# A change to a kernel

A Trainium2 kernel in raw Bass. Each change is traced through the code before it is run; then its result is given, and at the end why.

## The inputs

From the reference program:

~~~python
kernel_name = 'mk_pixart_resid_d4_seqx_r8_2682c3'
~~~

The reference program's inputs, by name, type and shape:

~~~text
x: float32 [2, 512, 128]
ctx_1024: float32 [2, 77, 128]
cond_1024: float32 [2, 128]
mask_BxS_bf0: bool [2, 512]
mask_BxS2_bf0: bool [2, 77]
L0_xcond_W_att: float32 [256, 128]
L0_xcond_V_att: float32 [128, 1]
L0_xcond_Wi: float32 [256, 384]
L0_xcond_Uh: float32 [128, 384]
L0_xcond_b: float32 [384]
L0_ffn_ws1: float32 [128, 128]
L0_ffn_bs1: float32 [128]
L0_ffn_ws2: float32 [128, 128]
L0_ffn_bs2: float32 [128]
L0_ffn_We1: float32 [31, 128, 128]
L0_ffn_Be1: float32 [31, 128]
L0_ffn_We2: float32 [31, 128, 128]
L0_ffn_Be2: float32 [31, 128]
L0_ffn_Wr: float32 [128, 31]
L0_ffn_br: float32 [31]
L1_xcond_n1_w: float32 [6, 256, 128]
L1_xcond_n1_b: float32 [6, 256]
L1_xcond_n2_w: float32 [6, 256, 128]
L1_xcond_n2_b: float32 [6, 256]
L1_xcond_n3_w: float32 [6, 256, 128]
L1_xcond_n3_b: float32 [6, 256]
L1_xcond_qkv_w: float32 [6, 384, 128]
L1_xcond_so_w: float32 [6, 128, 128]
L1_xcond_cq_w: float32 [6, 128, 128]
L1_xcond_ck_w: float32 [6, 128, 128]
L1_xcond_cv_w: float32 [6, 128, 128]
L1_xcond_co_w: float32 [6, 128, 128]
L1_xcond_f1_w: float32 [6, 512, 128]
L1_xcond_f1_b: float32 [6, 512]
L1_xcond_f2_w: float32 [6, 128, 512]
L1_xcond_f2_b: float32 [6, 128]
L1_ffn_w1: float32 [512, 128]
L1_ffn_b1: float32 [512]
L1_ffn_w2: float32 [128, 512]
L1_ffn_b2: float32 [128]
L2_xcond_q_mu: float32 [1, 1, 128]
L2_xcond_q_logsig: float32 [1, 1, 128]
L2_xcond_lnkv_g: float32 [128]
L2_xcond_lnkv_b: float32 [128]
L2_xcond_lnq_g: float32 [128]
L2_xcond_lnq_b: float32 [128]
L2_xcond_lnm_g: float32 [128]
L2_xcond_lnm_b: float32 [128]
L2_xcond_lnp_g: float32 [128]
L2_xcond_lnp_b: float32 [128]
L2_xcond_wk: float32 [128, 128]
L2_xcond_bk: float32 [128]
L2_xcond_wv: float32 [128, 128]
L2_xcond_bv: float32 [128]
L2_xcond_wq: float32 [128, 128]
L2_xcond_bq: float32 [128]
L2_xcond_wu: float32 [128, 128]
L2_xcond_bu: float32 [128]
L2_xcond_w1: float32 [128, 128]
L2_xcond_b1: float32 [128]
L2_xcond_w2: float32 [128, 128]
L2_xcond_b2: float32 [128]
L2_ffn_gate_w: float32 [128, 64]
L2_ffn_shared_gate_w: float32 [128, 1]
L2_ffn_shared_gate_up_w: float32 [128, 512]
L2_ffn_shared_down_w: float32 [256, 128]
L2_ffn_expert_gate_up_w: float32 [64, 128, 128]
L2_ffn_expert_down_w: float32 [64, 64, 128]
L3_xcond_attn1_wq: float32 [128, 1024]
L3_xcond_attn1_wk: float32 [128, 1024]
L3_xcond_attn1_wv: float32 [128, 1024]
L3_xcond_attn1_wo: float32 [1024, 128]
L3_xcond_attn1_bo: float32 [128]
L3_xcond_attn2_wq: float32 [128, 1024]
L3_xcond_attn2_wk: float32 [128, 1024]
L3_xcond_attn2_wv: float32 [128, 1024]
L3_xcond_attn2_wo: float32 [1024, 128]
L3_xcond_attn2_bo: float32 [128]
L3_xcond_ff_w1: float32 [128, 1024]
L3_xcond_ff_b1: float32 [1024]
L3_xcond_ff_w2: float32 [512, 128]
L3_xcond_ff_b2: float32 [128]
L3_xcond_norm1_w: float32 [128, 256]
L3_xcond_norm1_b: float32 [256]
L3_xcond_norm2_w: float32 [128, 256]
L3_xcond_norm2_b: float32 [256]
L3_xcond_norm3_w: float32 [128, 256]
L3_xcond_norm3_b: float32 [256]
L3_ffn_gate_w: float32 [8, 128]
L3_ffn_gate_b: float32 [8]
L3_ffn_w1: float32 [8, 128, 512]
L3_ffn_b1: float32 [8, 512]
L3_ffn_w2: float32 [8, 512, 128]
L3_ffn_b2: float32 [8, 128]
~~~

## The kernel

This version passes the check below. Parts that the changes do not touch are left out, as marked.

~~~python
import math
from collections import namedtuple
from contextlib import ExitStack, contextmanager
import numpy as np
import concourse.bass as bass
from concourse import mybir
F32 = mybir.dt.float32
BF16 = mybir.dt.bfloat16
U8 = mybir.dt.uint8
ALU = mybir.AluOpType
ACT = mybir.ActivationFunctionType
AX = mybir.AxisListType
P = 128
B, T, D = 2, 512, 128
NT = B * T // P
# ... lines 16 to 22 stand in the diff
         ("cos", T), ("sin", T), ("tri", 128), ("ones", 128),
         ("wr2", 65), ("wr3", 8), ("b2x3", 128)]
OWN = [("n1", 256), ("n2", 256), ("n3", 256), ("nb1", 2), ("nb2", 2), ("nb3", 2),
       ("q", 128), ("qs", 128), ("k", 128), ("ks", 128), ("v", 128), ("so", 512)]
LAYER = [("f1b", 4),
         ("cq", 128), ("cqs", 128), ("ck", 128), ("cks", 128), ("cv", 128), ("co", 512), ("f1", 512), ("f2", 512)]
SLOT = [("q_mu", 1), ("q_ls", 1), ("lnkv_g", 1), ("lnkv_b", 1), ("lnq_g", 1), ("lnq_b", 1), ("lnm_g", 1),
        ("lnm_b", 1), ("bk", 1), ("bv", 1), ("bq", 1), ("b1", 1),
        ("wk", 128), ("wv", 128), ("wq", 128), ("wu", 128), ("w1", 128), ("w2", 128)]
CROSS3 = [("nw1", 256), ("nw2", 256), ("nw3", 256), ("nb1", 2), ("nb2", 2), ("nb3", 2), ("fb1", 8),
          ("fw1", 1024), ("fw2", 512)]
ROWS = [("br0", 31), ("f_b1", 512), ("f_b2", 128), ("bu", 128), ("s_b2", 128), ("lnp_g", 128), ("lnp_b", 128),
        ("xcls", 256), ("bo1", 128), ("bo2", 128), ("ffb2", 128), ("gb3", 8), ("l1f2b", 6 * 128)]
def offsets(layout):
    out, at = {}, 0
    for name, n in layout:
        out[name] = (at, n)
        at += n
    return out, at
def part(tile, layout, name):
# ... lines 43 to 45 left out
def stage(nc, names):
    with ExitStack() as ctx:
        sems = namedtuple("Semaphores", names)(*[ctx.enter_context(nc.semaphore(nc.get_next_instruction_name() + n))
                                                 for n in names.split()])
        with nc.Block() as block:
            yield block, sems
        for sem in sems:
            nc.gpsimd.sem_clear(sem)
        nc.all_engine_barrier()
# ... lines 55 to 58 left out
def layer_norm(nc, k, src, outT, scale=None, shift=None, keep=None, loads=None, loaded=None):
    xh = keep if keep is not None else k.xh
    with stage(nc, "stats aggr var rstd norm turned done") as (block, s):
        @block.vector
        def _(e):
# ... lines 64 to 75 left out
            for i in range(NT):
                if i % TPB == 0:
                    e.wait_ge(s.rstd, i // TPB + 1)
                e.tensor_scalar(xh[:, i, :], src[:, i, :], k.mv[:, i, 0:1], k.rstd[:, i:i + 1],
                                ALU.subtract, ALU.mult).then_inc(s.norm, 1)
# ... lines 81 to 83 left out
        def _(e):
            for b in range(B):
                half = slice(TPB * b, TPB * (b + 1))
                e.wait_ge(s.var, b + 1)
                e.tensor_tensor(k.rstd[:, half], k.var[:, half], k.mhalf[:, half], ALU.pow).then_inc(s.rstd, 1)
# ... lines 89 to 94 left out
        def _(e):
            for b in range(B):
                e.wait_ge(s.turned, TPB * (b + 1))
                dst = outT[:, b * T:(b + 1) * T]
                if scale is None:
                    e.activation(dst, k.ps[:, b, :], ACT.Copy).then_inc(s.done, 1)
                else:
                    e.activation(dst, k.ps[:, b, :], ACT.Identity, scale=scale[b], bias=shift[b]).then_inc(s.done, 1)
def add_tokens(nc, k, acc, tileT):
    with stage(nc, "turned added") as (block, s):
# ... lines 105 to 114 left out
def modulation(nc, k, w, bias, out, loaded=None):
    with stage(nc, "made done") as (block, s):
        @block.tensor
        def _(e):
            if loaded:
                e.wait_ge(*loaded)
            for n in range(3):
                for c in range(2):
                    mm = e.matmul(k.ps[:, 0, 4 * n + 2 * c:4 * n + 2 * c + 2], w[n][:, c * P:(c + 1) * P], k.condT,
                                  start=(n == 0 and c == 0), stop=True, skip_group_check=True)
            mm.then_inc(s.made, 1)
        @block.vector
        def _(e):
            e.wait_ge(s.made, 1)
            for n in range(3):
                for c in range(2):
                    e.tensor_scalar(out[:, n, c, :], k.ps[:, 0, 4 * n + 2 * c:4 * n + 2 * c + 2], bias[n][:, c:c + 1],
                                    1.0 - c, ALU.add, ALU.add).then_inc(s.done, 1)
def recurrence(nc, k, small, nT, hist):
    g_ = lambda n: part(small, SMALL, n)
    w_h, w_e, v_rep, encT = g_("w_att_h"), g_("w_att_e"), g_("v_rep"), g_("ctxT")
    wi_x, wi_c, uh = g_("wi_x"), g_("wi_c"), g_("uh")
    with ExitStack() as ctx:
        zeros = sbuf(ctx, nc, "zeros", [P, T], BF16)
        gx = sbuf(ctx, nc, "gx", [P, T, 3, B])
        encw = sbuf(ctx, nc, "encw", [P, 3, B, S])
        uh_h = sbuf(ctx, nc, "uh_h", [P, P])
        tanh_s = sbuf(ctx, nc, "tanh_s", [P, B, S])
        expo = sbuf(ctx, nc, "expo", [P, B, S])
        junk = sbuf(ctx, nc, "junk", [P, 8, S])
        z_prod = sbuf(ctx, nc, "z_prod", [P, B, S])
# ... lines 146 to 152 stand in the diff
            @block.tensor
            def _(e):
                for g in range(3):
                    for b in range(B):
                        e.matmul(k.ps[:, 2 * g + b, :], wi_x[:, g * P:(g + 1) * P], nT[:, b * T:(b + 1) * T],
                                 start=True, stop=True).then_inc(s.made, 1)
                for g in range(3):
                    mm = e.matmul(k.ps[:, 6, g * B * S:(g + 1) * B * S], wi_c[:, g * P:(g + 1) * P], encT,
                                  start=(g == 0), stop=True, skip_group_check=True)
                mm.then_inc(s.made, 1)
            @block.vector
            def _(e):
                e.memset(zeros[:], 0.0).then_inc(s.halved, 1)
                e.tensor_scalar(uh_h[:], uh[:, H * P:(H + 1) * P], 0.5, None, ALU.mult).then_inc(s.halved, 1)
            @block.scalar
            def _(e):
                for g in range(3):
                    for b in range(B):
                        e.wait_ge(s.made, 2 * g + b + 1)
                        e.activation(gx[:, 0:T, g, b], k.ps[:, 2 * g + b, :], ACT.Identity,
# ... lines 173 to 247 stand in the diff
                    e.tensor_copy(hist[:, b:b + 1, 0], g_("h0")[:, b:b + 1]).then_inc(s.h_ready, 1)
                def gate(g, b):
# ... lines 250 to 286 stand in the diff
    W = wr.shape[1]
    with ExitStack() as ctx:
        lg = sbuf(ctx, nc, "lg", [P, NT, W])
        pr = sbuf(ctx, nc, "pr", [P, NT, E])
        mask = sbuf(ctx, nc, "mask", [P, NT, E])
        keep = sbuf(ctx, nc, "keep", [P, NT, E])
        best = sbuf(ctx, nc, "best", [P, NT, 8])
        red = sbuf(ctx, nc, "red", [P, 4, NT])
        wide = lambda v: v.unsqueeze(2).to_broadcast([P, NT, E])
        psl = k.ps[:, 0:2, 0:TPB * W].rearrange("p b (i w) -> p b i w", w=W)
        psp = k.ps[:, 2:4, 0:TPB * E].rearrange("p b (i w) -> p b i w", w=E)
        n_mask = 4 + 3 + NT + 1
        with stage(nc, "logits step exps counts") as (block, s):
            @block.tensor
            def _(e):
                for i in range(NT):
                    mm = e.matmul(psl[:, i // TPB, i % TPB, :], nT[:, i * P:(i + 1) * P], wr, start=(i % TPB == 0),
                                  stop=True, skip_group_check=True)
                mm.then_inc(s.logits, 1)
                if capacity is not None:
                    e.wait_ge(s.step, n_mask)
                    for i in range(NT):
                        for j in range(i + 1):
                            mm = e.matmul(psp[:, i // TPB, i % TPB, :], k.tri if j == i else k.ones, mask[:, j, :],
                                          start=(i % TPB == 0 and j == 0), stop=(j == i), skip_group_check=True)
# ... lines 312 to 317 left out
            def _(e):
# ... lines 319 to 325 left out
                if bias is not None:
                    for b in range(B):
                        link(e.tensor_tensor(lgb[:, b], psl[:, b], bias.unsqueeze(1).to_broadcast([P, TPB, W]), ALU.add))
# ... lines 329 to 332 left out
                if gate_col is not None:
                    e.tensor_scalar(lg[:, :, E:W], lg[:, :, E:W], -1.0, None, ALU.mult)
# ... lines 335 to 337 left out
                link(e.reciprocal(red[:, 2, :], red[:, 1, :]))
                link(e.tensor_tensor(pr[:], lg[:, :, 0:E], wide(red[:, 2, :]), ALU.mult))
                for i in range(NT):
                    link(e.max(best[:, i, :], pr[:, i, :]))
                link(e.tensor_tensor(mask[:], pr[:], best[:, :, top - 1:top].to_broadcast([P, NT, E]), ALU.is_ge))
                link(e.tensor_tensor(gates[:, 0:NT, 0:E], pr[:], mask[:], ALU.mult))
                if normed:
                    link(e.tensor_reduce(red[:, 3, :], best[:, :, 0:top], AX.X, ALU.add))
                    link(e.reciprocal(red[:, 0, :], red[:, 3, :]))
                    link(e.tensor_tensor(gates[:, 0:NT, 0:E], gates[:, 0:NT, 0:E], wide(red[:, 0, :]), ALU.mult))
                if capacity is not None:
# ... lines 349 to 352 left out
                    link(e.tensor_tensor(gates[:, 0:NT, 0:E], gates[:, 0:NT, 0:E], keep[:], ALU.mult))
                if gate_col is not None:
                    link(e.tensor_scalar(lg[:, :, E:W], lg[:, :, E:W], 1.0, None, ALU.add))
                    link(e.reciprocal(lg[:, :, E:W], lg[:, :, E:W]))
                    a, n = gate_col
                    link(e.tensor_copy(gates[:, 0:NT, a:a + n], lg[:, :, E:W].to_broadcast([P, NT, n])))
NE = 32
EU = 4
def experts(nc, k, nT, acc, gates, blocks, b2x, func):
    with ExitStack() as ctx:
# ... lines 363 to 368 left out
        with stage(nc, "turned gt biased summed up act down " + " ".join(f"load{u}" for u in range(EU))) as (block, s):
# ... lines 370 to 380 left out
            def _(e):
# ... lines 382 to 384 left out
                for i in range(NT):
                    mm = e.matmul(tile(down[1], i), gT[:, i * P:(i + 1) * P], b2x, start=(i % TPB == 0), stop=True,
                                  skip_group_check=True)
                mm.then_inc(s.biased, 1)
                with e.Fori(0, NE // EU) as turn:
                    n = turn * EU
                    for u in range(EU):
# ... lines 392 to 396 left out
                        if v == 1:
                            for x in (u - 1, u):
                                for b in range(B):
                                    e.wait_ge(s.act, 2 * n + 2 * x + b + 1)
                                    e.wait_ge(s.summed, 8 * n + (8 * x + 4 * b - 4 if x else 4 * b + 1))
                                    for i in range(TPB * b, TPB * (b + 1)):
                                        mm = e.matmul(tile(down[x % 2], i), hid[x % 2][:, i * P:(i + 1) * P],
                                                      w[x][:, P:2 * P], start=(i % TPB == 0), stop=True, skip_group_check=True)
                                    mm.then_inc(s.down, 1)
            @block.scalar
            def _(e):
                for b in range(B):
                    e.wait_ge(s.turned, TPB * (b + 1))
                    e.activation(gT[:, b * T:(b + 1) * T], down[0][0:NE, b, :], ACT.Copy).then_inc(s.gt, 1)
                with e.Fori(0, NE // EU) as turn:
                    n = turn * EU
                    for u in range(EU):
                        v = u % 2
                        for b in range(B):
                            e.wait_ge(s.up, 2 * n + 2 * u + b + 1)
                            e.activation(hid[v][:, b * T:(b + 1) * T], up[v][:, b, :], func,
                                         bias=w[u][:, 2 * P:2 * P + 1]).then_inc(s.act, 1)
            @block.vector
            def _(e):
# ... lines 421 to 423 left out
                with e.Fori(0, NE // EU) as turn:
                    n = turn * EU
                    for u in range(EU):
                        for i in range(NT):
# ... lines 428 to 430 left out
                            e.scalar_tensor_tensor(acc[:, i, :], tile(down[u % 2], i), gates[:, i, bass.ds(n + u, 1)],
                                                   acc[:, i, :], ALU.mult, ALU.add).then_inc(s.summed, 1)
NPAIR = 34
GU = 4
def gated_experts(nc, k, nT, acc, gates, blocks):
    with ExitStack() as ctx:
# ... lines 437 to 440 left out
        gate, up = k.ps[:, 0:2, :], k.ps[:, 2:4, :]
# ... lines 442 to 449 left out
        with stage(nc, "gate up act hidden down summed " + " ".join(f"load{u}" for u in range(GU))) as (block, s):
# ... lines 451 to 463 left out
            def _(e):
                def hidden(n, u, before):
                    e.wait_ge(load[u], (n - u) * (16 // GU) + 16)
                    for b in range(B):
                        if before:
                            e.wait_ge(s.act, 2 * n + (b - 1))
                        e.matmul(gate[:, b, :], w[u][:, 0:P], nT[:, b * T:(b + 1) * T], start=True, stop=True).then_inc(s.gate, 1)
# ... lines 471 to 473 left out
                def pair(n, u, following):
                    if following:
                        hidden(n + 1, (u + 1) % GU, True)
                    for b in range(B):
                        e.wait_ge(s.hidden, 2 * n + (b + 1))
                        e.wait_ge(s.summed, 16 * n + (8 * b + 8))
                        for i in range(TPB * b, TPB * (b + 1)):
                            for x in range(2):
                                mm = e.matmul(tile(down[x], i), hid[u % 2][64 * x:64 * x + 64, i * P:(i + 1) * P],
                                              w[u][64 * x:64 * x + 64, 2 * P:3 * P], start=(i % TPB == 0), stop=True,
                                              skip_group_check=True)
# ... lines 485 to 488 left out
            def _(e):
                def silu(n, before):
                    for b in range(B):
                        e.wait_ge(s.gate, 2 * n + (b + 1))
                        if before:
                            e.wait_ge(s.hidden, 2 * n + (b - 1))
                        e.activation(sil[:, b * T:(b + 1) * T], gate[:, b, :], ACT.Silu).then_inc(s.act, 1)
# ... lines 496 to 498 left out
            def _(e):
                def hidden(n, v):
                    for b in range(B):
                        e.wait_ge(s.act, 2 * n + (b + 1))
                        e.wait_ge(s.up, 2 * n + (b + 1))
                        e.tensor_tensor(hid[v][:, b * T:(b + 1) * T], sil[:, b * T:(b + 1) * T], up[:, b, :],
                                        ALU.mult).then_inc(s.hidden, 1)
                def pair(n, u, following):
                    if following:
                        hidden(n + 1, (u + 1) % 2)
                    for b in range(B):
                        e.wait_ge(s.down, 2 * n + (b + 1))
                        for x in range(2):
                            for i in range(TPB * b, TPB * (b + 1)):
                                e.wait_ge(s.summed, 16 * n + (8 * b + 4 * x + i % TPB + (13 if x else 5)))
                                column = 2 * n + x
                                e.scalar_tensor_tensor(acc[:, i, :], tile(down[x], i),
                                                       gates[:, i, column:column + 1] if isinstance(n, int) else
                                                       gates[:, i, bass.ds(column, 1)],
                                                       acc[:, i, :], ALU.mult, ALU.add).then_inc(s.summed, 1)
# ... lines 519 to 522 left out
HG = 4
# ... lines 524 to 530 left out
def rotate(e, dst, x_ps, xs_ps, cos, sin, tmp, step, base):
    e.tensor_tensor(tmp, xs_ps, sin, ALU.mult).then_inc(step, 1)
    e.tensor_tensor(dst, x_ps, cos, ALU.mult).then_inc(step, 1)
    e.wait_ge(step, base + 2)
    return e.tensor_tensor(dst, dst, tmp, ALU.add)
def project_rotated(nc, k, jobs, vjob, parts_dram):
    with ExitStack() as ctx:
# ... lines 538 to 540 left out
        todo = [(n, w, ws, src, c, m) for n, (w, ws, src, cols, _, _) in enumerate(jobs) for c, m in cols]
        wv, vparts = vjob
        with stage(nc, "made rots rotated high rest middle last stored0 stored1 stored2 stored3 sent vmade vkept") as (block, s):
            @block.tensor
            def _(e):
                for n, (_, w, ws, src, c, m) in enumerate(todo):
# ... lines 547 to 550 left out
                for n, (srcT, rows, _) in enumerate(vparts):
# ... lines 552 to 555 left out
            def _(e):
# ... lines 557 to 562 left out
                for n, (j, _, _, _, c, m) in enumerate(todo):
# ... lines 564 to 573 left out
            def _(e):
                def middle_part(n):
                    j, _, _, _, c, m = todo[n]
                    e.wait_ge(s.rest, n + 1)
                    e.activation(part3[j][:, 1, c:c + m], flat[j][:, c:c + m], ACT.Copy).then_inc(s.middle, 1)
                for n, (j, _, _, _, c, m) in enumerate(todo):
                    e.wait_ge(s.rotated, n + 1)
                    e.activation(part3[j][:, 0, c:c + m], flat[j][:, c:c + m], ACT.Copy).then_inc(s.high, 1)
# ... lines 582 to 584 left out
                for n, (_, rows, dst) in enumerate(vparts):
                    e.wait_ge(s.vmade, n + 1)
                    e.activation(dst, k.ps[0:rows, 4 + n % 4, 0:P].rearrange("p (h c) -> p h c", c=8),
                                 ACT.Copy).then_inc(s.vkept, 1)
            @block.gpsimd
            def _(e):
                for n, (j, _, _, _, c, m) in enumerate(todo):
# ... lines 592 to 595 left out
            def _(e):
                stored = [s.stored0, s.stored1, s.stored2, s.stored3]
                def spread(n):
                    j, _, _, _, c, m = todo[n]
                    e.wait_ge(stored[n], 16)
                    for row, which in enumerate(jobs[j][5]):
# ... lines 602 to 611 left out
def attend(nc, k, qS, kS, keys, V, out, scale, max_dram, ahead):
    units = [(b, g) for b in range(B) for g in range(HG)]
    NU = len(units)
# ... lines 615 to 619 left out
    bank = lambda at: at % 4 if at < begin else at % 2
    with ExitStack() as ctx:
# ... lines 622 to 625 left out
        with stage(nc, "mps mred high split turned mrow stored0 stored1 sc prob av kept " + " ".join(f"sent{m}" for m in range(NU))) as (block, s):
            sent = [s.sent0, s.sent1, s.sent2, s.sent3, s.sent4, s.sent5, s.sent6, s.sent7]
            @block.tensor
            def _(e):
                def max_scores(m, i, heads=range(4)):
                    b, g = units[m]
                    k0 = keys[b][0][0]
                    for j in heads:
# ... lines 634 to 638 left out
                        mm = e.matmul(k.ps[:, bank(at), c:c + NK], qS[0:ROWS_QK, h, b * T + i * P:b * T + (i + 1) * P],
                                      kS[0:ROWS_QK, h, k0:k0 + NK], start=(per == 4 or j == 0), stop=True,
                                      skip_group_check=True)
# ... lines 642 to 668 left out
                for t, (n, x) in enumerate(steps):
# ... lines 670 to 679 left out
                    for p in range(2):
                        if t:
                            e.wait_ge(s.prob, 2 * t - 1 + p)
                        for j in (2 * p, 2 * p + 1):
                            mm = e.matmul(k.ps[0:cnt, 2 + j, :], kS[0:ROWS_ALL, 4 * g + j, k0:k0 + cnt],
                                          qS[0:ROWS_ALL, 4 * g + j, b * T:(b + 1) * T], start=True, stop=True,
                                          skip_group_check=True)
# ... lines 687 to 696 left out
            def _(e):
                def keep_max(m):
# ... lines 699 to 701 left out
                    e.activation(mrow[:, m % ahead, :], k.psb[0:8, 7, 0:T], ACT.Copy).then_inc(s.mrow, 1)
                def keep_out(n):
                    b, g = units[n]
                    e.wait_ge(s.av, nk * (n + 1))
                    e.activation(out[:, g, b * T:(b + 1) * T], k.ps[:, 6, :], ACT.Copy).then_inc(s.kept, 1)
                for m in range(ahead):
                    keep_max(m)
                for t, (n, x) in enumerate(steps):
                    cnt = keys[units[n][0]][x][1]
                    for p in range(2):
# ... lines 712 to 714 left out
                        e.activation(prob[0:cnt, t % 2, 2 * p:2 * p + 2, :], k.ps[0:cnt, 2 + 2 * p:4 + 2 * p, :], ACT.Exp,
                                     scale=scale).then_inc(s.prob, 1)
# ... lines 717 to 756 left out
def project_heads(nc, k, w, out, acc):
    units = [(b, g) for b in range(B) for g in range(HG)]
    with ExitStack() as ctx:
        inv = sbuf(ctx, nc, "inv", [P, B, T])
        pair = sbuf(ctx, nc, "pair", [P, B, T])
        o = lambda g, b: out[:, g, b * T:(b + 1) * T]
        with stage(nc, "pair first both floor inv wide scaled made summed") as (block, s):
            @block.gpsimd
            def _(e):
                for b in range(B):
                    e.tensor_tensor(pair[:, b, :], o(2, b), o(3, b), ALU.add).then_inc(s.pair, 1)
                e.tensor_tensor(inv[:, 1, :], o(0, 1), o(1, 1), ALU.add).then_inc(s.pair, 1)
                e.wait_ge(s.pair, 3)
                e.tensor_tensor(inv[:, 1, :], inv[:, 1, :], pair[:, 1, :], ALU.add).then_inc(s.pair, 1)
            @block.tensor
            def _(e):
                for n, (b, g) in enumerate(units):
                    e.wait_ge(s.inv, b + 1)
# ... lines 775 to 786 left out
            def _(e):
                e.tensor_tensor(inv[:, 0, :], o(0, 0), o(1, 0), ALU.add).then_inc(s.first, 1)
                e.wait_ge(s.first, 1)
                e.wait_ge(s.pair, 1)
                e.tensor_tensor(inv[:, 0, :], inv[:, 0, :], pair[:, 0, :], ALU.add).then_inc(s.both, 1)
                for b in range(B):
# ... lines 793 to 796 left out
                    e.tensor_scalar(inv[:, b, :], inv[:, b, :], 1e-30, None, ALU.max).then_inc(s.floor, 1)
                    e.wait_ge(s.floor, b + 1)
                    e.reciprocal(inv[:, b, :], inv[:, b, :]).then_inc(s.inv, 1)
                for n, (b, g) in enumerate(units):
                    e.wait_ge(s.wide, n + 1)
                    e.tensor_tensor(o(g, b), o(g, b), k.ps[:, n % 6, :], ALU.mult).then_inc(s.scaled, 1)
# ... lines 803 to 806 left out
def project_out(nc, k, w, src, acc, rows=None):
    n_c = len(w)
    with stage(nc, "made summed") as (block, s):
# ... lines 810 to 818 left out
        def _(e):
# ... lines 820 to 823 left out
            if rows is not None:
                for b in range(B):
                    a = acc[:, TPB * b:TPB * (b + 1), :]
                    e.wait_ge(s.summed, b + 1)
                    e.tensor_tensor(a, a, rows.unsqueeze(1).to_broadcast([P, TPB, D]), ALU.add).then_inc(s.summed, 1)
def hidden_layer(nc, k, w, bias, nT, out, func, loads=None):
    units = [(c, b) for c in range(len(w)) for b in range(B)]
    with stage(nc, "made kept") as (block, s):
# ... lines 832 to 840 left out
        def _(e):
            for n, (c, b) in enumerate(units):
                e.wait_ge(s.made, n + 1)
                e.activation(out[c][:, b * T:(b + 1) * T], k.ps[:, n % 8, :], func, bias=bias[c]).then_inc(s.kept, 1)
def transformer(nc, k, small, z, ctxT, own_dram, layers, masks, rows, sel_dram):
    with ExitStack() as ctx:
# ... lines 847 to 863 left out
        W = lambda n: part(own, OWN, n) if n in offsets(OWN)[0] else part(w, LAYER, n)
        with stage(nc, "load filled zeroed ones bias sent") as (block, s):
            @block.sync
            def _(e):
# ... lines 868 to 870 left out
                e.wait_ge(s.bias, 1)
                e.wait_ge(s.filled, 4)
                for dst, row in ((kS, mrow[:, 0:B * T]), (cS, mrow[:, B * T:])):
                    e.dma_start(dst[ROW_MASK:ROW_MASK + 1, :, :],
                                row.unsqueeze(1).to_broadcast([1, NH, row.shape[1]])).then_inc(s.sent, 16)
# ... lines 876 to 886 left out
            def _(e):
                e.activation(identb[:], k.ident, ACT.Copy).then_inc(s.ones, 1)
            @block.vector
            def _(e):
# ... lines 891 to 896 left out
                e.tensor_scalar(mrow[:], m8[:], -1e30, None, ALU.mult).then_inc(s.bias, 1)
# ... lines 898 to 905 left out
        with nc.Fori(0, 6) as layer:
            def start_rest(e):
                e.dma_start(w[:], layers[layer]).then_inc(w_in, 16)
                e.dma_start(f2b[:], rows[layer].to_broadcast([P, D])).then_inc(w_in, 16)
# ... lines 910 to 948 left out
def quantized_net(nc, k, x, w1T, w2T, rows):
    b1, b2 = part(rows, ROWS, "f_b1"), part(rows, ROWS, "f_b2")
    with ExitStack() as ctx:
# ... lines 952 to 971 left out
        with stage(nc, "load abs total step") as (block, s):
# ... lines 973 to 977 left out
            def _(e):
                e.wait_ge(s.abs, 2)
                e.matmul(k.ps[:, 0, 0:2], k.ones, wsum[:], start=True, stop=True).then_inc(s.total, 1)
            @block.vector
            def _(e):
# ... lines 983 to 991 left out
                e.wait_ge(s.total, 1)
# ... lines 993 to 998 left out
        def quantize(src, dst, width, n):
            with stage(nc, "sq maxed eps rstd amax step norm") as (block, s):
                @block.scalar
                def _(e):
                    for i in range(NT):
                        if i:
                            e.wait_ge(s.sq, i)
                        e.activation(sq[:, 0:width], src[:, i, :], ACT.Square, accum_out=ms[:, i:i + 1]).then_inc(s.sq, 1)
# ... lines 1007 to 1011 left out
                def _(e):
# ... lines 1013 to 1018 left out
                    e.tensor_scalar(k.var[:], ms[:], 1.0 / width, EPS, ALU.mult, ALU.add).then_inc(s.eps, 1)
                    e.wait_ge(s.rstd, 1)
                    for i in range(NT):
                        e.tensor_scalar(src[:, i, :], src[:, i, :], k.rstd[:, i:i + 1], None, ALU.mult).then_inc(s.norm, 1)
# ... lines 1023 to 1028 left out
                    for i in range(NT):
                        e.tensor_scalar(src[:, i, :], src[:, i, :], sc[:, i:i + 1], ROUND, ALU.mult, ALU.add).then_inc(s.norm, 1)
# ... lines 1031 to 1038 left out
        with stage(nc, "turned kept made scaled biased act") as (block, s):
# ... lines 1040 to 1050 left out
            def _(e):
                for b in range(B):
                    e.wait_ge(s.turned, TPB * (b + 1))
                    e.activation(xqT[:, b * T:(b + 1) * T], psb[:, b, 0:T], ACT.Copy).then_inc(s.kept, 1)
# ... lines 1055 to 1064 left out
        with stage(nc, "turned kept made scaled summed") as (block, s):
            units = [(c, b) for c in range(4) for b in range(B)]
# ... lines 1067 to 1081 left out
            def _(e):
                for n, (c, b) in enumerate(units):
                    e.wait_ge(s.turned, n + 1)
                    e.activation(hqT[:, c, b * T:(b + 1) * T], psb[:, n % 4, 0:T], ACT.Copy).then_inc(s.kept, 1)
            @block.vector
            def _(e):
                e.wait_ge(s.made, 1)
                for i in range(NT):
                    e.scalar_tensor_tensor(xr[:, i, :], k.ps[:, 4 + i // TPB, (i % TPB) * P:(i % TPB + 1) * P],
                                           back[:, i:i + 1], b2, ALU.mult, ALU.add).then_inc(s.scaled, 1)
                e.wait_ge(s.scaled, NT)
                e.tensor_tensor(x[:], x[:], xr[:], ALU.add).then_inc(s.summed, 1)
def slots(nc, k, small, x, noise_T, ctx_tok, weights, rows):
    R = lambda n: part(rows, ROWS, n)
    with ExitStack() as ctx:
        w = sbuf(ctx, nc, "w", [P, sum(n for _, n in SLOT)])
        W = lambda n: part(w, SLOT, n)
# ... lines 1099 to 1117 left out
        both = sbuf(ctx, nc, "both", [P, B, D])
# ... lines 1119 to 1124 left out
        with stage(nc, "step var rstd turned kept kmade vmade kkept vumade sig") as (block, s):
            @block.vector
            def _(e):
# ... lines 1128 to 1135 left out
                for b in range(B):
                    e.tensor_scalar(xn[0:S, b, :], ctx_tok[0:S, b, :], mv[0:S, b, 0:1], rs[0:S, b:b + 1], ALU.subtract,
                                    ALU.mult).then_inc(s.step, 1)
                for b in range(B):
                    e.tensor_tensor(both[:, b, :], R("xcls")[:, b * D:(b + 1) * D], R("s_b2"), ALU.add).then_inc(s.step, 1)
# ... lines 1141 to 1163 left out
            def _(e):
                e.wait_ge(s.turned, 1)
                e.activation(cn[:], k.ps[:, 0, 0:B * S], ACT.Identity, scale=W("lnkv_g"), bias=W("lnkv_b")).then_inc(s.kept, 1)
# ... lines 1167 to 1186 left out
        with nc.Fori(0, 3):
            layer_norm(nc, k, sl, sT, pair(W("lnq_g")), pair(W("lnq_b")))
            with stage(nc, "qmade qkept logits step exps upd inv") as (block, s):
                @block.tensor
                def _(e):
# ... lines 1192 to 1197 left out
                    for b in range(B):
                        e.wait_ge(s.step, 3 * B + b + 1)
                        for i in range(TPB):
                            mm = e.matmul(k.ps[:, 4 + 2 * b + i // 2, (i % 2) * 256:(i % 2) * 256 + D + 1],
                                          at[0:S, b, i * P:(i + 1) * P], vu[0:S, b, :], start=(i % 2 == 0), stop=True,
                                          skip_group_check=True)
                        mm.then_inc(s.upd, 1)
                @block.scalar
                def _(e):
# ... lines 1207 to 1209 left out
                    for b in range(B):
                        e.wait_ge(s.step, 2 * b + 2)
                        e.activation(at[0:S, b, :], k.ps[0:S, 2 + b, :], ACT.Exp, scale=math.sqrt(D), bias=mx[0:S, b:b + 1],
                                     accum_out=sm[0:S, b:b + 1]).then_inc(s.exps, 1)
# ... lines 1214 to 1273 left out
def attention3(nc, k, srcT, keysT, keys, w_qkv, wo, bo, x):
# ... lines 1275 to 1280 left out
    with ExitStack() as ctx:
# ... lines 1282 to 1290 left out
        inv = sbuf(ctx, nc, "inv", [P, 1, T])
# ... lines 1292 to 1318 left out
        with stage(nc, "load0 load1 qk qkept vmade vkept mps mred high split turned rows sc prob av added sums inv "
# ... lines 1320 to 1330 left out
            def _(e):
# ... lines 1332 to 1366 left out
                def pair(G, n, u, b, following):
# ... lines 1368 to 1411 left out
                    for a in range(2):
                        mm = e.matmul(k.ps[64 * a:64 * a + 64, 7, :], k.ones[0:cnt, 0:64],
                                      psum_keys[:, a, :] if nk > 1 else prob[0:cnt, u, a, :], start=True, stop=True,
                                      skip_group_check=True)
# ... lines 1416 to 1418 left out
            def _(e):
# ... lines 1420 to 1435 left out
                def pair(G, n, u, b, following):
                    if following:
                        keep_qk(G + 1, 1 - u)
                    for x_, (_, cnt) in enumerate(keys[b]):
                        slot = x_ % 2 if nk > 1 else u
                        for a in range(2):
# ... lines 1442 to 1448 left out
                            e.activation(prob[0:cnt, slot, a, :], k.ps[0:cnt, 4 + a, :], ACT.Exp,
                                         scale=1.0 / math.sqrt(DH3)).then_inc(s.prob, 1)
# ... lines 1451 to 1493 left out
def glu_net(nc, k, nT, w, x, rows):
    W = lambda n: part(w, CROSS3, n)
    units = [(c, b) for c in range(4) for b in range(B)]
    with ExitStack() as ctx:
        g = sbuf(ctx, nc, "g", [P, 4, B * T])
        hid = sbuf(ctx, nc, "hid", [P, 4, B * T])
        with stage(nc, "made act out") as (block, s):
# ... lines 1501 to 1510 left out
            def _(e):
                for n, (c, b) in enumerate(units):
                    e.wait_ge(s.made, n + 1)
                    e.activation(g[:, c, b * T:(b + 1) * T], k.ps[:, 2 * (n % 4), :], ACT.Gelu,
                                 bias=W("fb1")[:, 4 + c:5 + c]).then_inc(s.act, 1)
# ... lines 1516 to 1523 left out
def model(nc, A, out):
    with ExitStack() as ctx:
# ... lines 1526 to 1540 left out
        ps = ctx.enter_context(nc.psum_tensor("ps", [P, 8, 512], F32))
        k.ps = ps[:]
        k.psb = ps[:].bitcast(BF16)
        g_ = lambda n: part(small, SMALL, n)
        R = lambda n: part(rows, ROWS, n)
# ... lines 1546 to 1558 left out
        with ExitStack() as c:
            hist = sbuf(c, nc, "hist", [P, B, T + 1])
# ... lines 1561 to 1581 left out
        with ExitStack() as c:
            w = sbuf(c, nc, "w3", [P, sum(n for _, n in CROSS3)])
            W = lambda n: part(w, CROSS3, n)
# ... lines 1585 to 1615 left out
def laid_out(a):
# ... lines 1617 to 1629 left out
    half = 4
    inv = 1.0 / 10000.0 ** (np.arange(half, dtype=f) / half)
# ... lines 1632 to 1641 left out
    small = pack(SMALL, dict(
        ident=np.eye(P, dtype=f), w_att_h=a["L0_xcond_W_att"][:P], w_att_e=a["L0_xcond_W_att"][P:],
        v_rep=np.repeat(a["L0_xcond_V_att"], P, 1), wi_x=a["L0_xcond_Wi"][:P], wi_c=a["L0_xcond_Wi"][P:],
        uh=a["L0_xcond_Uh"], gru_b=col(a["L0_xcond_b"]), ctxT=ctx.transpose(2, 0, 1).reshape(P, B * S), condT=cond.T,
# ... lines 1646 to 1715 left out
~~~

## The check

Each version is built for the chip and then run in the instruction-level simulator with its race detector on. The run must end, and the outputs must be finite and agree with the reference within bounds. A version can fail by a data race, a semaphore race, a deadlock, NaN or inf, wrong values, a read of memory that it has not written, or a refusal by the build. The simulator fills memory that was never written with NaN and refuses most reads of bytes that still belong to an earlier tile.

## Change 1, to the kernel above

~~~diff
--- before.py
+++ after.py
@@ -16,7 +16,7 @@
 TPB = T // P
 S = 77
 EPS = 1e-5
-KEEP_WARM = 6
+KEEP_WARM = 2
 SMALL = [("ident", 128), ("w_att_h", 128), ("w_att_e", 128), ("v_rep", 128), ("wi_x", 384), ("wi_c", 384),
          ("uh", 384), ("gru_b", 3), ("ctxT", B * S), ("condT", B), ("h0", B),
          ("wr0", 31), ("b2x0", 128),
@@ -146,7 +146,7 @@
         v2 = {n: sbuf(ctx, nc, n, [P, B]) for n in "total inv rh tr tz hh half zc zh z_sum pre_z".split()}
         total, inv, rh, tr, tz, hh, half, zc, zh, z_sum, pre_z = v2.values()
         rec, pre = (sbuf(ctx, nc, n, [P, 3, B]) for n in ("rec", "pre"))
-        rec_r, rec_zh = k.ps[:, 4, :], k.ps[:, 5, :]
+        rec_ps = [k.ps[:, 4 + b, :] for b in range(B)]
         att, sco = ([k.ps[:, n + b, :] for b in range(B)] for n in (0, 2))
         Z, R, H = 0, 1, 2
         with stage(nc, "made kept halved") as (block, s):
@@ -173,75 +173,75 @@
                                      bias=g_("gru_b")[:, g:g + 1]).then_inc(s.kept, 1)
                 e.wait_ge(s.made, 7)
                 e.activation(encw[:].rearrange("p g b s -> p (g b s)"), k.ps[:, 6, 0:3 * B * S], ACT.Copy).then_inc(s.kept, 1)
-        with stage(nc, "h_ready att_ps tanh_done scores exp_done recr_ps reczh_ps "
-                       "inv_done recr reczh rh_done half_done pre_r pre_z pre_h z_prod z_sum r_done z_done hh_done "
-                       "zc_done zh_done") as (block, s):
+        with stage(nc, "h_ready att_ps tanh_done scores exp_done r_ps zh_ps inv_done recr reczh rh_done half_done "
+                       "pre_r pre_z pre_h z_prod z_sum r_done z_done hh_done zc_done zh_done") as (block, s):
+            units = [(t, b) for t in range(T) for b in range(B)]
+            NU = len(units)
             @block.tensor
             def _(e):
-                def add_context():
-                    for b in range(B):
-                        e.matmul(att[b][:, 0:S], w_e, encT[:, b * S:(b + 1) * S], start=True, stop=False)
-                add_context()
-                for t in range(T):
-                    now = hist[:, :, t]
-                    for b in range(B):
-                        e.wait_ge(s.h_ready, 2 * t + b + 1)
-                        e.matmul(att[b][:, 0:S], w_h, hist[:, b, t:t + 1].to_broadcast([P, S]), start=False,
-                                 stop=True).then_inc(s.att_ps, 1)
-                    e.matmul(rec_r[:, 0:B], uh[:, R * P:(R + 1) * P], now, start=True, stop=True).then_inc(s.recr_ps, 1)
-                    for b in range(B):
-                        e.wait_ge(s.tanh_done, 2 * t + b + 1)
-                        e.matmul(sco[b][:, 0:S], v_rep, tanh_s[:, b, :], start=True, stop=True).then_inc(s.scores, 1)
-                    e.matmul(rec_zh[:, 0:B], uh[:, Z * P:(Z + 1) * P], now, start=True, stop=True, skip_group_check=True)
-                    e.matmul(rec_zh[:, B:2 * B], uh_h[:], now, start=False, stop=True,
-                             skip_group_check=True).then_inc(s.reczh_ps, 1)
+                def add_context(b):
+                    e.matmul(att[b][:, 0:S], w_e, encT[:, b * S:(b + 1) * S], start=True, stop=False)
+                for b in range(B):
+                    add_context(b)
+                for n, (t, b) in enumerate(units):
+                    now = hist[:, b, t:t + 1]
+                    e.wait_ge(s.h_ready, n + 1)
+                    e.matmul(att[b][:, 0:S], w_h, now.to_broadcast([P, S]), start=False, stop=True).then_inc(s.att_ps, 1)
+                    e.matmul(rec_ps[b][:, 0:1], uh[:, R * P:(R + 1) * P], now, start=True, stop=True,
+                             skip_group_check=True).then_inc(s.r_ps, 1)
+                    e.wait_ge(s.tanh_done, n + 1)
+                    e.matmul(sco[b][:, 0:S], v_rep, tanh_s[:, b, :], start=True, stop=True).then_inc(s.scores, 1)
+                    e.matmul(rec_ps[b][:, 1:2], uh[:, Z * P:(Z + 1) * P], now, start=True, stop=True, skip_group_check=True)
+                    e.matmul(rec_ps[b][:, 2:3], uh_h[:], now, start=True, stop=True,
+                             skip_group_check=True).then_inc(s.zh_ps, 1)
+                    if n + B < NU:
+                        add_context(b)
                     for _ in range(KEEP_WARM):
                         e.matmul(k.ps[:, 7, :], zeros[:, 0:P], zeros[:], start=True, stop=True)
-                    if t + 1 < T:
-                        add_context()
             @block.scalar
             def _(e):
-                for t in range(T):
-                    for b in range(B):
-                        e.wait_ge(s.att_ps, 2 * t + b + 1)
+                for n in range(NU + 1):
+                    if n:
+                        t, b = units[n - 1]
+                        e.wait_ge(s.z_prod, n)
+                        e.activation(junk[:, 6 + b, :], z_prod[:, b, :], ACT.Copy,
+                                     accum_out=z_sum[:, b:b + 1]).then_inc(s.z_sum, 1)
+                    if n < NU:
+                        t, b = units[n]
+                        e.wait_ge(s.att_ps, n + 1)
                         e.activation(tanh_s[:, b, :], att[b][:, 0:S], ACT.Tanh).then_inc(s.tanh_done, 1)
-                    for b in range(B):
-                        if t:
-                            e.wait_ge(s.z_prod, 2 * (t - 1) + b + 1)
-                            e.wait_ge(s.pre_h, 2 * (t - 1) + b + 1)
-                        e.wait_ge(s.scores, 2 * t + b + 1)
+                    if n:
+                        t, b = units[n - 1]
+                        e.wait_ge(s.pre_r, n)
+                        e.activation(tr[:, b:b + 1], pre[:, R, b:b + 1], ACT.Tanh, scale=0.5).then_inc(s.r_done, 1)
+                        e.wait_ge(s.pre_z, n)
+                        e.activation(tz[:, b:b + 1], pre_z[:, b:b + 1], ACT.Tanh, scale=0.5).then_inc(s.z_done, 1)
+                        e.wait_ge(s.rh_done, n)
+                        e.wait_ge(s.pre_h, n)
+                        e.wait_ge(s.r_done, n)
+                        e.activation(hh[:, b:b + 1], tr[:, b:b + 1], ACT.Tanh, scale=rh[:, b:b + 1],
+                                     bias=pre[:, H, b:b + 1]).then_inc(s.hh_done, 1)
+                    if n < NU:
+                        t, b = units[n]
+                        e.wait_ge(s.scores, n + 1)
                         e.activation(expo[:, b, :], sco[b][:, 0:S], ACT.Exp,
                                      accum_out=total[:, b:b + 1]).then_inc(s.exp_done, 1)
-                    for b in range(B):
-                        e.wait_ge(s.z_prod, 2 * t + b + 1)
-                        e.activation(junk[:, 6 + b, :], z_prod[:, b, :], ACT.Copy,
-                                     accum_out=z_sum[:, b:b + 1]).then_inc(s.z_sum, 1)
-                    e.wait_ge(s.pre_r, 2 * t + 2)
-                    e.activation(tr[:], pre[:, R, :], ACT.Tanh, scale=0.5).then_inc(s.r_done, 1)
-                    e.wait_ge(s.pre_z, 2 * t + 2)
-                    e.activation(tz[:], pre_z[:], ACT.Tanh, scale=0.5).then_inc(s.z_done, 1)
-                    e.wait_ge(s.rh_done, t + 1)
-                    e.wait_ge(s.r_done, t + 1)
-                    for b in range(B):
-                        e.wait_ge(s.pre_h, 2 * t + b + 1)
-                        e.activation(hh[:, b:b + 1], tr[:, b:b + 1], ACT.Tanh, scale=rh[:, b:b + 1],
-                                     bias=pre[:, H, b:b + 1]).then_inc(s.hh_done, 1)
             @block.gpsimd
             def _(e):
-                for t in range(T):
-                    for b in range(B):
-                        if t:
-                            e.wait_ge(s.z_sum, 2 * (t - 1) + b + 1)
-                        e.wait_ge(s.exp_done, 2 * t + b + 1)
-                        e.tensor_tensor(z_prod[:, b, :], encw[:, Z, b, :], expo[:, b, :], ALU.mult).then_inc(s.z_prod, 1)
-                    e.wait_ge(s.reczh, t + 1)
-                    if t:
-                        e.wait_ge(s.z_done, t)
-                    for b in range(B):
-                        e.wait_ge(s.inv_done, 2 * t + b + 1)
-                        e.wait_ge(s.z_sum, 2 * t + b + 1)
+                for n in range(NU + 1):
+                    if n:
+                        t, b = units[n - 1]
+                        e.wait_ge(s.reczh, n)
+                        e.wait_ge(s.inv_done, n)
+                        if n > B:
+                            e.wait_ge(s.z_done, n - B)
+                        e.wait_ge(s.z_sum, n)
                         e.tensor_scalar(pre_z[:, b:b + 1], z_sum[:, b:b + 1], inv[:, b:b + 1], rec[:, Z, b:b + 1],
                                         ALU.mult, ALU.add).then_inc(s.pre_z, 1)
+                    if n < NU:
+                        t, b = units[n]
+                        e.wait_ge(s.exp_done, n + 1)
+                        e.tensor_tensor(z_prod[:, b, :], encw[:, Z, b, :], expo[:, b, :], ALU.mult).then_inc(s.z_prod, 1)
             @block.vector
             def _(e):
                 for b in range(B):
@@ -250,37 +250,37 @@
                     return e.tensor_tensor_reduce(junk[:, 2 * g + b, :], encw[:, g, b, :], expo[:, b, :],
                                                   inv[:, b:b + 1], rec[:, g, b:b + 1], ALU.mult, ALU.add,
                                                   pre[:, g, b:b + 1])
-                for t in range(T):
-                    e.wait_ge(s.h_ready, 2 * t + 2)
-                    e.tensor_scalar(half[:], hist[:, :, t], 0.5, None, ALU.mult).then_inc(s.half_done, 1)
-                    e.wait_ge(s.recr_ps, t + 1)
-                    e.tensor_tensor(rec[:, R, :], rec_r[:, 0:B], gx[:, t, R, :], ALU.add).then_inc(s.recr, 1)
-                    if t:
-                        e.wait_ge(s.pre_z, 2 * t)
-                    e.wait_ge(s.exp_done, 2 * t + 1)
-                    e.reciprocal(inv[:, 0:1], total[:, 0:1]).then_inc(s.inv_done, 1)
-                    e.wait_ge(s.recr, t + 1)
-                    e.wait_ge(s.inv_done, 2 * t + 1)
-                    gate(R, 0).then_inc(s.pre_r, 1)
-                    e.wait_ge(s.exp_done, 2 * t + 2)
-                    e.reciprocal(inv[:, 1:2], total[:, 1:2]).then_inc(s.inv_done, 1)
-                    e.wait_ge(s.reczh_ps, t + 1)
-                    e.tensor_tensor(rec[:, 0:3:2, :], rec_zh[:, 0:2 * B].rearrange("p (g b) -> p g b", b=B),
-                                    gx[:, t, 0:3:2, :], ALU.add).then_inc(s.reczh, 1)
-                    e.tensor_copy(rh[:], rec_zh[:, B:2 * B]).then_inc(s.rh_done, 1)
-                    e.wait_ge(s.inv_done, 2 * t + 2)
-                    gate(R, 1).then_inc(s.pre_r, 1)
-                    e.wait_ge(s.reczh, t + 1)
-                    for b in range(B):
+                for n in range(NU + 1):
+                    if n:
+                        t, b = units[n - 1]
+                        if n > B:
+                            e.wait_ge(s.pre_z, n - B)
+                        e.wait_ge(s.exp_done, n)
+                        e.reciprocal(inv[:, b:b + 1], total[:, b:b + 1]).then_inc(s.inv_done, 1)
+                        e.wait_ge(s.zh_ps, n)
+                        e.tensor_tensor(rec[:, 0:3:2, b], rec_ps[b][:, 1:3], gx[:, t, 0:3:2, b], ALU.add).then_inc(s.reczh, 1)
+                        e.tensor_copy(rh[:, b:b + 1], rec_ps[b][:, 2:3]).then_inc(s.rh_done, 1)
+                        e.wait_ge(s.recr, n)
+                        e.wait_ge(s.inv_done, n)
+                        gate(R, b).then_inc(s.pre_r, 1)
+                        e.wait_ge(s.reczh, n)
                         gate(H, b).then_inc(s.pre_h, 1)
-                    e.wait_ge(s.z_done, t + 1)
-                    e.tensor_scalar(zc[:], tz[:], -0.5, 0.5, ALU.mult, ALU.add).then_inc(s.zc_done, 1)
-                    e.wait_ge(s.half_done, t + 1)
-                    e.scalar_tensor_tensor(zh[:], tz[:], 1.0, half[:], ALU.add, ALU.mult).then_inc(s.zh_done, 1)
-                    e.wait_ge(s.zc_done, t + 1)
-                    e.wait_ge(s.zh_done, t + 1)
-                    for b in range(B):
-                        e.wait_ge(s.hh_done, 2 * t + b + 1)
+                    if n < NU:
+                        t, b = units[n]
+                        e.wait_ge(s.h_ready, n + 1)
+                        e.tensor_scalar(half[:, b:b + 1], hist[:, b:b + 1, t], 0.5, None, ALU.mult).then_inc(s.half_done, 1)
+                        e.wait_ge(s.r_ps, n + 1)
+                        e.tensor_tensor(rec[:, R, b:b + 1], rec_ps[b][:, 0:1], gx[:, t, R, b:b + 1], ALU.add).then_inc(s.recr, 1)
+                    if n:
+                        t, b = units[n - 1]
+                        e.wait_ge(s.z_done, n)
+                        e.tensor_scalar(zc[:, b:b + 1], tz[:, b:b + 1], -0.5, 0.5, ALU.mult, ALU.add).then_inc(s.zc_done, 1)
+                        e.wait_ge(s.half_done, n)
+                        e.scalar_tensor_tensor(zh[:, b:b + 1], tz[:, b:b + 1], 1.0, half[:, b:b + 1], ALU.add,
+                                               ALU.mult).then_inc(s.zh_done, 1)
+                        e.wait_ge(s.zc_done, n)
+                        e.wait_ge(s.zh_done, n)
+                        e.wait_ge(s.hh_done, n)
                         e.scalar_tensor_tensor(hist[:, b:b + 1, t + 1], hh[:, b:b + 1], zc[:, b:b + 1], zh[:, b:b + 1],
                                                ALU.mult, ALU.add).then_inc(s.h_ready, 1)
 def router(nc, k, nT, wr, E, top, gates, bias=None, normed=False, capacity=None, gate_col=None):
~~~

### Trace

1. The diff, in order.
 - `KEEP_WARM` goes from 6 to 2: dummy matmuls into PSUM bank 7.
 - `rec_r` (bank 4) and `rec_zh` (bank 5) become `rec_ps[b]`, bank 4 + b, with columns 0, 1 and 2 holding R, Z and H/2.
 - The semaphores `recr_ps` and `reczh_ps` become `r_ps` and `zh_ps`; `units` has NU = 2·512 = 1024 entries, with n = 2t + b.
 - Tensor queue: one trip per unit, with `add_context(b)` for unit n+2 at the end of the trip.
 - Scalar queue: 1025 trips, in which unit n−1's gates sit between unit n's tanh and exp.
 - GpSimd queue: `pre_z` of unit n−1, then `z_prod` of unit n.
 - Vector queue: the first part of unit n−1, then `half` and `recr` of unit n, then the update of unit n−1.

2. Bank 7: `zeros` is written in the earlier stage and has no writer here. No printed line of this stage reads bank 7, and all dummy matmuls are on the tensor queue. Fewer of them alters no value.

3. Does the new nesting deadlock? `h_ready` starts at 2 from the two `tensor_copy` lines. Unit n's tensor trip waits for n+1.
 - First trips: n=0 needs 1 and n=1 needs 2, both already there. Vector trip 0 does `half` and `recr` of unit 0. Scalar trip 0 does tanh and exp of unit 0, and GpSimd trip 0 does `z_prod` of unit 0.
 - Trip 1: Scalar makes `z_sum` 1, then tanh of unit 1 (`h_ready` 2, present). Vector takes `exp_done` 1 and `zh_ps` 1 and makes `pre_r`, `pre_h` and `recr` 2. GpSimd takes `reczh` 1 and `z_sum` 1 and makes `pre_z` 1. Scalar makes `z_done` 1 and `hh_done` 1. Vector then brings `h_ready` to 3, which is what tensor unit 2 needs.
 - Middle: after trip 100 the count is 102, and unit 101 needs 102.
 - Last: trip 1024 skips the `n < NU` blocks and needs counts of 1024, each made for unit 1023. The count closes without a cycle.

4. Are the SBUF buffers reused safely?
 - `expo[b]`: unit n's exp follows Scalar's waits for `z_prod` n and `pre_h` n, which cover every reader of unit n−2.
 - `total[b]`: the same `pre_h` wait follows the reciprocal.
 - `z_prod[b]`: GpSimd waits for `z_sum` n before writing unit n.
 - `z_sum[b]`: Scalar had waited for `pre_z` n−1 before making unit n−1's sum.
 - `inv[b]` and `rec[:, Z, b]`: Vector waits for `pre_z` n−B before rewriting them.
 - `pre_z[b]`: closed by `z_done` n−B.
 - `rh[b]`: the previous Vector trip waited for `hh_done` n−1.
 - `tz`, `tr` and `hh`: `pre_r` n comes from a Vector trip later than the previous update, whose inputs were waited on through `zc_done`, `zh_done` and `hh_done`.
 - `tanh_s[b]`: Scalar waited for `scores` n in trip n−1, so the scores matmul of unit n−2 is complete.
 These all close.

5. `att` and `sco`: `add_context(b)` for unit n+2 follows `e.wait_ge(s.tanh_done, n + 1)`, so the reader of `att[b]` is done. The scores matmul of unit n follows `h_ready` n+1, which comes from the update of unit n−2 through `hh_done`, and Scalar's exp of unit n−2 comes before that hh on its FIFO queue with the `exp_done` wait in Vector. Banks 0 to 3 are one owner at a time.

6. `rec_ps[b]` flags: three matmuls with `start=True` write disjoint columns. By the Trainium skill's PSUM page, `first_mm` clears bits over the whole bank but keeps data, so columns 0 and 1 survive the later starts; nothing accumulates onto them. Values are right. Shapes: `rec[:, 0:3:2, b]`, `rec_ps[b][:, 1:3]` and `gx[:, t, 0:3:2, b]` are each [128, 2], with one PSUM input.

7. Is the read of column 0 kept apart from the writes of columns 1 and 2 of the same bank? Tensor, for unit n:
 `e.matmul(rec_ps[b][:, 0:1], ...).then_inc(s.r_ps, 1)`
 `e.wait_ge(s.tanh_done, n + 1)`
 then scores, then `e.matmul(rec_ps[b][:, 1:2], ...)` and the write to `2:3`.
 Vector, for unit n:
 `e.wait_ge(s.r_ps, n + 1)`
 `e.tensor_tensor(rec[:, R, b:b + 1], rec_ps[b][:, 0:1], ...).then_inc(s.recr, 1)`.
 The bytes differ, but both are in bank 4 + b over all 128 partitions.

8. Is there an indirect order? The Z matmul waits only for `tanh_done` n+1. Scalar's tanh of unit n waits for `att_ps` n+1, and before it `z_prod` n. `z_prod` n needs `exp_done` n. None of these is raised after `recr` n+1: `recr` is waited on only by Vector itself in trip n+1. In the other direction, Vector's read of unit n waits for `r_ps` n+1 and `h_ready` n+1, neither of which follows the Z matmul; `zh_ps` n+1 is awaited only in trip n+1.
 With n=0: after the R matmul, Vector may read bank 4 column 0 while tensor, on `tanh_done` 1, writes bank 4 columns 1 and 2. With n=100, bank 4 again, Vector reaches the read only after the gates of unit 99, while tensor needs just Scalar's tanh of unit 100. Unordered on every trip, 1024 times.

9. Does that matter with different bytes? The PSUM page states that a TensorE write and a VectorE read in one bank and quadrant collide whatever the address: an error is raised and the reader mostly gets wrong data. The removed code had R in bank 4 and Z/H in bank 5, so `recr` read bank 4 while the tensor queue wrote bank 5; that separation is gone.

10. The other accesses to these banks: Vector's reads of columns 1:3 of unit n−1 follow `zh_ps` n. The next writer of that bank is the R matmul of unit n+1, which waits for `h_ready` n+2, made by the update of unit n−1 after those reads. Unit n's matmuls in between go to the other bank. Only the pair of step 7 is open.

11. Weighing: the counts reach their ends, the SBUF reuse is ordered and the values would be right. One fault stands: `rec_ps[b][:, 0:1]` read by Vector against the Z and H matmuls into the same bank, with no ordering either way. Whether it is reported rests on bank-level checking, since the bytes are disjoint; the check counts a bank conflict as a data race. The forecast is a PSUM bank conflict in the recurrence, at the first units.

Verdict before the run: it fails with a data race (chance of passing: 22 in 100).

### Result

The version failed with a data race.

~~~text
PsumBankConflict: PSUM bank conflict (core 0): PE WRITE(ps) and the earlier DVE READ(ps) both use PSUM bank 4, partitions 0-31, and nothing orders them: the earlier instruction is DVE instruction #32 and engine PE is only synchronized with DVE instructions through #29.
Prior Instruction I-32075 : DVE TensorTensor wait:S[I-302r_ps]>=1 out=[dt.float32@I-232rec_set+2:[[6, 128], [1, 1]]] in=[dt.float32@ps_set+2048:[[4096, 128], [1, 1]], dt.float32@I-214gx_set+2:[[3072, 128], [1, 1]]] op=AluOpType.add  update:S[I-305recr]++1
Current Instruction I-329 :  PE Matmult out=[dt.float32@ps_set+2049:[[4096, 128], [1, 1]]] in=[dt.float32@I-212hist_set:[[1026, 128], [1, 1]], dt.float32@I-49small_set+1280:[[3465, 128], [1, 128]]] start_tensor_calc=True stop_tensor_calc=True tile_size=(128, 128) tile_position=(0, 0) 
~~~

## Trying a fix

Steps 7 to 9 found it: DVE instruction #32 (I-32075) reads column 0 of bank 4; the PE write I-329 is the Z matmul at ps_set+2049, and PE knows DVE only through #29. R needs its own bank; bank 6 is free in this stage.

~~~diff
--- before.py
+++ after.py
@@ -148,4 +148,5 @@
         rec, pre = (sbuf(ctx, nc, n, [P, 3, B]) for n in ("rec", "pre"))
         rec_ps = [k.ps[:, 4 + b, :] for b in range(B)]
+        rec_r = k.ps[:, 6, :]
         att, sco = ([k.ps[:, n + b, :] for b in range(B)] for n in (0, 2))
         Z, R, H = 0, 1, 2
@@ -188,5 +189,5 @@
                     e.wait_ge(s.h_ready, n + 1)
                     e.matmul(att[b][:, 0:S], w_h, now.to_broadcast([P, S]), start=False, stop=True).then_inc(s.att_ps, 1)
-                    e.matmul(rec_ps[b][:, 0:1], uh[:, R * P:(R + 1) * P], now, start=True, stop=True,
+                    e.matmul(rec_r[:, b:b + 1], uh[:, R * P:(R + 1) * P], now, start=True, stop=True,
                              skip_group_check=True).then_inc(s.r_ps, 1)
                     e.wait_ge(s.tanh_done, n + 1)
@@ -271,5 +272,5 @@
                         e.tensor_scalar(half[:, b:b + 1], hist[:, b:b + 1, t], 0.5, None, ALU.mult).then_inc(s.half_done, 1)
                         e.wait_ge(s.r_ps, n + 1)
-                        e.tensor_tensor(rec[:, R, b:b + 1], rec_ps[b][:, 0:1], gx[:, t, R, b:b + 1], ALU.add).then_inc(s.recr, 1)
+                        e.tensor_tensor(rec[:, R, b:b + 1], rec_r[:, b:b + 1], gx[:, t, R, b:b + 1], ALU.add).then_inc(s.recr, 1)
                     if n:
                         t, b = units[n - 1]
~~~

Z and H of unit n no longer share a bank with its R read. The new sharing, R of unit n+1 against the read of unit n in bank 6, is closed: tensor waits for `h_ready` n+2, raised by Vector after that read. The barrier closes the earlier stage's use of bank 6. No count changes and no wait is added. The remaining risk is a fault hidden behind the first, such as one around the two starts for Z and H. Chance of passing: 86 in 100.

The patched version failed with a data race.

~~~text
PsumBankConflict: PSUM bank conflict (core 0): PE WRITE(ps) and the earlier DVE READ(ps) both use PSUM bank 6, partitions 0-31, and nothing orders them: the earlier instruction is DVE instruction #32 and engine PE is only synchronized with DVE instructions through #30. Two engines may not access one 2048-byte PSUM bank within the same 32-partition quadrant at the same time, reads included and whether or not their bytes overlap (here partitions 0-127 on DVE and 0-127 on PE): the bank is one single-ported RAM per partition and the hardware does not arbitrate. On trn2 the NEFF runs to completion and NRT reports TRAINIUM_NC_ERROR_TYPE_PSUM_COLLISION (NRT_EXEC_COMPLETED_WITH_ERR, code 1004), a colliding read can return corrupted data and a colliding Activation or DVE write is mostly dropped; measured for every pairing of a PE write, an Activation read or write and a DVE read or write in one block, clean across quadrants and across banks. Order the two with a semaphore wait, or put them on different banks. (neuron-cc's scheduler fences such pairs, in a pass concourse does not run; Tile ser
~~~

### A second try, on top of the first

The first conflict is gone, but the patch fell short: its forecast of an order by `h_ready` n+2 fails at n=0. The two `tensor_copy` lines are DVE #29 and #30 and already make `h_ready` 2; `half` of unit 0 is #31 and its `recr` read #32. Unit 1's wait for 2 thus synchronizes PE only through #30, and its R matmul may write bank 6 before #32 has read it. From unit 2 on, `h_ready` n+1 comes from the end of Vector trip n-1, after the read of unit n-1. The single bank for both units, brought in by the patch, set this off. PE needs the read of unit n-1 counted before its R matmul: `recr` n. A second free bank is absent, since the dummies hold bank 7. The message is cut at its end.

~~~diff
--- before.py
+++ after.py
@@ -189,4 +189,6 @@
                     e.wait_ge(s.h_ready, n + 1)
                     e.matmul(att[b][:, 0:S], w_h, now.to_broadcast([P, S]), start=False, stop=True).then_inc(s.att_ps, 1)
+                    if n:
+                        e.wait_ge(s.recr, n)
                     e.matmul(rec_r[:, b:b + 1], uh[:, R * P:(R + 1) * P], now, start=True, stop=True,
                              skip_group_check=True).then_inc(s.r_ps, 1)
~~~

The wait puts every R matmul after the R read of the unit before, unit 1 included. It cannot close a cycle: `recr` 1 needs only `h_ready` 1 and `r_ps` 1, and for n of 2 or more the wait for `h_ready` n+1 already implies it. Later `recr` increments follow the counted ones on DVE. Banks 4 and 5 keep their order through updates of real units. What remains is a hidden fault in the later trips. Chance of passing: 88 in 100.

The patched version passed the check.

The run confirms both parts together, in the simulator only, as the patched version was not run on a chip. The patch cures the fault. The wait for `recr` n adds order only at unit 1. From unit 2 on, `h_ready` n+1 already implies it. Given up are the single bank per unit for R, Z and H and, at unit 1, the overlap of its R matmul with the `recr` read of unit 0. The first try said that R needs its own bank, which is too strong. By the printed code, a wait for `recr` n+1 before the Z matmul would also order the pair within the single bank; that was not run.

## Why change 1 failed

The deciding rule, in the messages and on the Trainium skill's PSUM page, is bank by quadrant, not address. That page says such an overlap raises an error and the reader mostly gets wrong data, so on a chip the result can be wrong when the two overlap.

The old code kept R in bank 4 and Z/H in bank 5. It also made both units' R values with one matmul per step and read them with one instruction, before the update that let the next step's R matmul start.

The first try's bank 6 added a second case of the rule, between units. A count met by its starting value orders nothing that comes later: the two `tensor_copy` lines admit units 0 and 1, so only units from 2 on wait for an update.

The trace in hindsight. The forecast was right, and by the real cause. Steps 7 and 8 decided it: the `tanh_done` path carries no order from the `recr` read. Recounted: `h_ready` reaches 102 after trip 100, unit 101 needs 102, and NU is 1024. The doubt in step 11, whether disjoint bytes in one bank are reported, is settled by the first message. The patched version keeps the `h_ready` hand-over of step 10 for banks 4 and 5, and the repeated `start=True` of step 6 for the Z and H matmuls, and passes with both. No deciding step rested on a left-out line.

To carry over. When a change packs matmul results that are read at different times into one PSUM bank, check that each read is ordered, before or after, against every matmul into that bank and quadrant, even at other columns, and recount the first trips, where a starting count may already meet the wait.
